# A change to a kernel

A Trainium2 kernel in raw Bass. Each change is traced through the code before it is run; then its result is given, and at the end why.

## The inputs

The reference program's inputs, by name, type and shape:

~~~text
x: float32 [50000, 96]
src: int32 [25000]
dst: int32 [25000]
edge_attr_4: float32 [25000, 4]
L0_gnn_W: float32 [2, 96, 384]
L0_gnn_att_src: float32 [2, 4, 96]
L0_gnn_att_dst: float32 [2, 4, 96]
L0_gnn_bias: float32 [2, 96]
L0_gnn_gamma: float32 [2, 96]
L0_gnn_beta: float32 [2, 96]
L1_gnn_W: float32 [96, 96]
L1_gnn_att_src: float32 [4, 24]
L1_gnn_att_dst: float32 [4, 24]
L1_gnn_bias: float32 [96]
L1_gnn_gamma: float32 [96]
L1_gnn_beta: float32 [96]
L2_gnn_W1: float32 [96, 96]
L2_gnn_b1: float32 [96]
L2_gnn_W2: float32 [96, 96]
L2_gnn_b2: float32 [96]
L3_gnn_W_node: float32 [96, 96]
L3_gnn_b_node: float32 [96]
L3_gnn_g_node: float32 [96]
L3_gnn_beta_node: float32 [96]
L3_gnn_W_edge: float32 [4, 96]
L3_gnn_b_edge: float32 [96]
L3_gnn_g_edge: float32 [96]
L3_gnn_beta_edge: float32 [96]
L3_gnn_W_msg: float32 [288, 96]
L3_gnn_b_msg: float32 [96]
L3_gnn_g_msg: float32 [96]
L3_gnn_beta_msg: float32 [96]
~~~

## The kernel

This version passes the check below. Parts that the changes do not touch are left out, as marked.

~~~python
from contextlib import ExitStack
from dataclasses import dataclass
import concourse.bass as bass
from concourse import mybir
F32 = mybir.dt.float32
I32 = mybir.dt.int32
ALU = mybir.AluOpType
ACT = mybir.ActivationFunctionType
AX = mybir.AxisListType
N = 50000
E = 25000
D = 96
H = 4
DH = D // H
P = 125
NT = N // P
ET = E // P
K = 8
HALF = K // 2
NSTEP = NT // K
ESTEP = ET // K
ROW = D + 2 * H
# ... lines 23 to 29 stand in the diff
WIDE = ROW + 2 * D
NOWHERE = 1 << 20
BIG = 1.0e30
EPS = 1e-5
SLOPE = 0.2
def build(nc, A, out):
# ... lines 36 to 41 left out
        def at(self, count):
            return self.base + count
    def signal(name):
        if name not in signals:
            signals[name] = Signal(name)
        return signals[name]
    class Chain:
        def __init__(self, eng, sig, per, step=0):
            self.eng, self.sig, self.per, self.step, self.k = eng, sig, per, step, 0
        def link(self, ins):
            self.k += 1
            ins.then_inc(self.sig.sem, 1)
            self.eng.wait_ge(self.sig.sem, self.sig.at(self.per * self.step + self.k))
# ... lines 55 to 63 left out
    class Step:
# ... lines 65 to 72 left out
        def turn(self, R):
            return self.c // R if self.i is None else (self.U // R) * self.i + self.c // R
        def after(self, n):
            return self.c >= n
    def pipeline(eng, n, stages, U=2, woven=()):
# ... lines 78 to 101 left out
            beside(c, None, c)
    def dram(name, shape):
        return nc.dram_tensor(name, shape, F32, kind="Internal").ap()
    t_h0 = dram("t_h0", [N, ROW])
# ... lines 106 to 112 stand in the diff
    t_c2 = dram("t_c2", [N + ER, D])
    t_v = dram("t_v", [N + ER, D])
    e_h3 = dram("e_h3", [ER, D])
    e_q = dram("e_q", [E, D])
    d_nf = dram("d_nf", [N, AGG])
    e_rx = dram("e_rx", [ER, 2 * D])
# ... lines 119 to 125 stand in the diff
    def edge_rows(table, step, w=None, tiles=K):
        part = table if table.shape[0] == ER else table[N:N + ER, :]
        v = part.rearrange("(p t) d -> p t d", t=EP)[:, bass.ds(step * K, tiles), :]
        return v if w is None else v[:, :, 0:w] if isinstance(w, int) else v[:, :, w[0]:w[1]]
    def in_two(eng, out, in_, sig):
        for part in (slice(0, WHOLE), slice(WHOLE, P)):
            eng.dma_start(out[part], in_[part]).then_inc(sig.sem, 16)
    def row1(v):
        return v.rearrange("(a d) -> a d", a=1)
    def sbw(name, shape, dt=F32):
        return whole.enter_context(nc.sbuf_tensor(name, shape, dt))
# ... lines 137 to 140 left out
    out_idx = sbw("out_idx", [P, ET], I32)
    fix_idx = sbw("fix_idx", [P, 1], I32)
# ... lines 143 to 149 left out
    keep = sbw("keep", [P, EP])
    count = sbw("count", [P, EP])
    dinv = sbw("dinv", [P, EP])
    place = sbw("place", [P, ET])
# ... lines 154 to 159 left out
    GATHER = bass.IndirectOffsetOnAxis
    def prepare(last_f):
        with ExitStack() as ctx:
            def sb(name, shape, dt=F32):
                return ctx.enter_context(nc.sbuf_tensor(name, shape, dt))
# ... lines 165 to 175 left out
            turned = ctx.enter_context(nc.psum_tensor("turned", [P, 2, P], F32))
            s_ld, s_pool, s_nx = signal("load_a"), signal("pool_chain"), signal("load_b")
            s_dve, s_pe = signal("dve_chain"), signal("pe_done")
            block = ctx.enter_context(nc.Block())
            @block.sync
            def _(sp):
                sp.dma_start(src_idx[:, :], A["src"].rearrange("(p t) -> p t", t=ET)).then_inc(s_ld.sem, 16)
                sp.dma_start(dst_idx[:, :], A["dst"].rearrange("(p t) -> p t", t=ET)).then_inc(s_ld.sem, 16)
                sp.wait_ge(s_pool.sem, s_pool.at(1))
                sp.dma_start(next_i[0:P - 1, :],
                             A["dst"].rearrange("(p t) -> p t", t=ET)[1:P, 0:1],
                             allow_slow_non_contiguous=True).then_inc(s_nx.sem, 16)
# ... lines 188 to 203 left out
            def _(dve):
# ... lines 205 to 227 left out
                dve.wait_ge(s_pe.sem, s_pe.at(1))
# ... lines 229 to 236 left out
            def _(pe):
                pe.wait_ge(s_dve.sem, s_dve.at(14))
                pe.wait_ge(s_pool.sem, s_pool.at(3))
                pe.transpose(turned[:, 0, :], rep[:, 0, :], ident[0:P, 0:P])
                pe.transpose(turned[:, 1, :], rep[:, 1, :], ident[0:P, 0:P]).then_inc(s_pe.sem, 1)
# ... lines 242 to 245 left out
        s_pe.base += 1
    def places(last_f):
        with ExitStack() as ctx:
            def sb(name, shape, dt=F32):
                return ctx.enter_context(nc.sbuf_tensor(name, shape, dt))
            dst_f, one, own = sb("pl_dst", [P, ET]), sb("pl_one", [P, ET]), sb("pl_own", [P, ET])
# ... lines 252 to 258 stand in the diff
                                               signal("dev_ready"), signal("pos_cleared"))
            block = ctx.enter_context(nc.Block())
            @block.gpsimd
            def _(pool):
                pool.iota(own_i[:, :], pattern=[[1, ET]], base=N, channel_multiplier=EP).then_inc(s_pool.sem, 1)
# ... lines 264 to 271 stand in the diff
                c.link(dve.memset(zero[:, :], 0.0))
                dve.memset(keep[:, :], 0.0)
                dve.memset(count[:, :], 0.0)
# ... lines 275 to 282 left out
                c.link(dve.tensor_tensor(keep[:, 0:ET], last_f[:, :], ends_first[:, :], ALU.subtract))
                c.link(dve.tensor_reduce(keep[:, ET:ET + 1], ends_first[:, :], AX.X, ALU.add))
# ... lines 285 to 295 left out
                dve.wait_ge(s_pe.sem, s_pe.at(1))
# ... lines 297 to 301 left out
                dve.tensor_scalar(slot[:, 2:3], own[:, 0:1], float(ET - N), None, ALU.add)
                c.link(dve.tensor_scalar(slot[:, 1:2], slot[:, 0:1], -float(ET + 1), None, ALU.add))
                c.link(dve.tensor_tensor(slot[:, 3:4], slot[:, 1:2], keep[:, ET:ET + 1], ALU.mult))
# ... lines 305 to 307 left out
            def _(pe):
                pe.wait_ge(s_dve.sem, s_dve.at(5))
                pe.matmul(before[:, :], mask_f[:, :], count[:, ET - 1:ET], start=True, stop=True).then_inc(s_pe.sem, 1)
            @block.scalar
            def _(act):
                act.wait_ge(s_dve.sem, s_dve.at(16))
                nc.scalar.activation(dinv[:, :], dinv[:, :], ACT.Sqrt).then_inc(s_dev.sem, 1)
        s_dve.base += 21
# ... lines 316 to 322 stand in the diff
                                    in_offset=GATHER(ap=src_idx[:, t:t + 1], axis=0))\
                .then_inc(sig.sem, 16)
        pool.wait_ge(sig.sem, sig.at(16 * (hi - lo)))
    def indices():
        with ExitStack() as ctx:
            src_f = ctx.enter_context(nc.sbuf_tensor("in_src", [P, ET], F32))
            has = ctx.enter_context(nc.sbuf_tensor("in_has", [P, ET], F32))
            pos = ctx.enter_context(nc.sbuf_tensor("in_pos", [P, NT], F32))
            s_ld, s_dve = signal("load_a"), signal("dve_chain")
            block = ctx.enter_context(nc.Block())
            @block.sync
            def _(sp):
                sp.dma_start(pos[:, :], t_pos[0:N, :].rearrange("(p t) a -> p (t a)", t=NT)).then_inc(s_ld.sem, 16)
            @block.vector
            def _(dve):
                c = Chain(dve, s_dve, 4)
                c.link(dve.tensor_copy(src_f[:, :], src_idx[:, :]))
                dve.tensor_scalar(has[:, :], place[:, :], 0.0, None, ALU.is_gt)
                c.link(dve.tensor_tensor(place[:, :], place[:, :], src_f[:, :], ALU.subtract))
                c.link(dve.tensor_tensor(place[:, :], place[:, :], has[:, :], ALU.mult))
                c.link(dve.tensor_tensor(now_idx[:, :], place[:, :], src_f[:, :], ALU.add))
                c.done()
                dve.wait_ge(s_ld.sem, s_ld.at(16))
                dve.tensor_scalar(alone[:, :], pos[:, :], 0.0, None, ALU.is_equal)
# ... lines 347 to 361 left out
    def bn_coefficients(name, gram, n, gamma, beta, scale, shift, bias=None):
        with ExitStack() as ctx:
# ... lines 364 to 368 left out
            s_var, s_dev, s_pe = signal("var_ready"), signal("dev_ready"), signal("pe_done")
# ... lines 370 to 372 left out
            def _(sp):
                for k, v in [(0, gamma), (1, beta)] + ([(10, bias)] if bias is not None else []):
                    sp.dma_start(col[:, k:k + 1], v.rearrange("(d a) -> d a", a=1),
                                 allow_slow_non_contiguous=True).then_inc(s_ld.sem, 16)
            @block.vector
            def _(dve):
# ... lines 379 to 396 left out
                dve.wait_ge(s_pe.sem, s_pe.at(1))
# ... lines 398 to 401 left out
            def _(act):
                act.wait_ge(s_var.sem, s_var.at(1))
                nc.scalar.activation(col[:, 5:6], col[:, 5:6], ACT.Sqrt, bias=eps_col[0:D, :]).then_inc(s_dev.sem, 1)
            @block.tensor
            def _(pe):
                pe.wait_ge(s_dve.sem, s_dve.at(n_link - 2))
                pe.transpose(wide[:, 0, :], rep[:, 0, :], ident[0:D, 0:D])
                pe.transpose(wide[:, 1, :], rep[:, 1, :], ident[0:D, 0:D]).then_inc(s_pe.sem, 1)
# ... lines 410 to 424 left out
            def _(sp):
                sp.dma_start(w[:, :, :], W.rearrange("c (h d) -> c h d", h=heads)).then_inc(s_ld.sem, 16)
                sp.dma_start(a[:, 0, :, :], a_src.partition_broadcast(D)).then_inc(s_ld.sem, 16)
                sp.dma_start(a[:, 1, :, :], a_dst.partition_broadcast(D)).then_inc(s_ld.sem, 16)
# ... lines 429 to 452 left out
    def node_phase(name, kind, loads, stores, width, weights, gat=None, held=None, bias=None, gamma=None,
# ... lines 454 to 464 left out
        U = 8 if kind in ("first", "layer") or lone else 4
# ... lines 466 to 471 left out
        with ExitStack() as ctx:
            def sb(nm, shape, dt=F32):
                return ctx.enter_context(nc.sbuf_tensor(f"{name}_{nm}", shape, dt))
# ... lines 475 to 489 left out
            R_tmp = 8 if kind == "first" or kind == "layer" and edge else 4
# ... lines 491 to 497 left out
            if kind in ("layer", "gcn", "last"):
                R_mid = 8 if kind == "layer" and edge else 4
                mid = sb("mid", [P, R_mid, K, D])
# ... lines 501 to 508 stand in the diff
            s_in = [[signal(f"load_{c}{r}") for r in range(deeps[j])] for j, c in enumerate("abc"[:len(loads)])]
            s_out = [[signal(f"store_{c}{r}") for r in range(rings[j])] for j, c in enumerate("abcd"[:len(stores)])]
            s_w, s_set, s_front, s_pool = signal("weights"), signal("setup"), signal("front"), signal("pool_ready")
            s_var, s_dev, s_scale = signal("var_ready"), signal("dev_ready"), signal("scale_ready")
            s_var0, s_dev0, s_scale0 = signal("var0_ready"), signal("dev0_ready"), signal("scale0_ready")
            s_norm, s_h, s_tr, s_hT = signal("normed"), signal("h_ready"), signal("turned"), signal("hT_ready")
            s_mm, s_ev, s_ev2 = signal("product_ready"), signal("product_used"), signal("product_used2")
            s_dve, s_dve0, s_pc = signal("dve_chain"), signal("dve_chain0"), signal("pool_chain")
            s_hb, s_gram, s_affine = signal("h_bias"), signal("summed"), signal("affine_ready")
            s_dves, s_dves0 = signal("scale_chain"), signal("scale_chain0")
            used = {"first": s_h, "gat": s_h, "join": s_front, "layer": s_front, "gcn": s_front if lone else s_pool,
# ... lines 520 to 523 left out
            with nc.Block() as setup:
# ... lines 525 to 538 left out
                        sp.wait_ge(s_w.sem, s_w.at(16 * n_w))
                @setup.vector
                def _(dve):
                    dve.memset(hT[:, :, :, :], 1.0)
# ... lines 543 to 550 stand in the diff
            if gat is not None:
                gat_weights(name, wide, *gat)
            x_in = [t[:, :, :, 0:D] for t in ins]
            block = ctx.enter_context(nc.Block())
            def over(v):
                return v[:, :].unsqueeze(1).broadcast_to(W3)
            def dinv_of(t):
                return dinv[:, bass.ds(t.s * K, K)].unsqueeze(2).broadcast_to(W3)
            def aggr_of(t):
                return aggr[:, bass.ds(t.s * K, K), :]
# ... lines 561 to 566 left out
            def arrived(eng, t, which):
                for j in which:
                    sg = s_in[j][t.c % deeps[j]]
                    eng.wait_ge(sg.sem, sg.at(32 * (t.turn(deeps[j]) + 1)))
            def stored(eng, t, j):
                R = rings[j]
                if t.after(R):
                    eng.wait_ge(s_out[j][t.c % R].sem, s_out[j][t.c % R].at(32 * t.turn(R)))
            @block.sync
            def _(sp):
                def load(t, which, used):
                    R = deeps[which[0]]
# ... lines 579 to 581 left out
                    for j in which:
                        table, w = loads[j]
# ... lines 584 to 594 left out
                def store_h(t):
                    if kind == "last" and edge:
                        sp.wait_ge(s_h.sem, s_h.at(t.s + 1))
# ... lines 598 to 611 left out
                for sg in s_out:
                    for r, x in enumerate(sg):
                        sp.wait_ge(x.sem, x.at(32 * len(range(r, NS, len(sg)))))
                woven.sp_end(sp)
            @block.vector
            def _(dve):
                def stream_free(t):
                    stored(dve, t, 0)
                    if t.after(rings[0]):
                        dve.wait_ge(s_h.sem, s_h.at(t.s - rings[0] + 1))
                def front(t):
# ... lines 623 to 625 left out
                    if kind == "gat":
# ... lines 627 to 629 left out
                        dve.scalar_tensor_tensor(buf_h(t)[:, :, 0:D], held[:, bass.ds(t.s * K, K), :], 0.0,
                                                 buf_in(0, t), ALU.max, ALU.add).then_inc(s_h.sem, 1)
# ... lines 632 to 733 left out
            def _(act):
# ... lines 735 to 761 left out
                def relu(t):
                    act.wait_ge(s_front.sem, s_front.at(t.s + 1))
                    nc.scalar.activation(buf_h(t), buf_h(t), ACT.Relu).then_inc(s_h.sem, 1)
                def evacuate(t):
# ... lines 766 to 768 left out
                    nc.scalar.copy(hT[0:D, t.c % R_hT, :, :], pT[:, t.c % R_pT, :, 0:HALF * P]).then_inc(s_hT.sem, 1)
                def back(t):
# ... lines 771 to 778 left out
                    nc.scalar.copy(buf_out(1, t)[:, :, 0:ROW], pO[:, t.b, :, 0:ROW]).then_inc(s_ev2.sem, 1)
# ... lines 780 to 790 left out
            def _(pe):
                def turn(t):
                    pe.wait_ge(s_h.sem, s_h.at(t.s + 1))
                    if t.after(R_pT):
                        pe.wait_ge(s_hT.sem, s_hT.at(t.s + 1 - R_pT))
                    for k in range(K):
                        last = pe.transpose(pT[:, t.c % R_pT, k // HALF, (k % HALF) * P:(k % HALF + 1) * P],
                                            buf_h(t)[:, k, 0:D], ident[0:P, 0:P])
                    last.then_inc(s_tr.sem, 1)
# ... lines 800 to 822 left out
                if kind == "last" and lone:
                    gram_edge(pe, gram, zeros, True)
                both = [(N1, turn), (N1 + to_product, product)]
                pipeline(pe, NS, (both[::-1] if product_first else both)
                         + ([(B + 1, sums_of)] if kind == "last" else []), U)
                if kind == "last" and edge:
                    gram_edge(pe, gram, zeros, False)
# ... lines 830 to 847 stand in the diff
                @block.gpsimd
                def _(pool):
                    woven.pool(pool)
            else:
                @block.gpsimd
                def _(pool):
                    def batch_norm(t):
                        c = Chain(pool, s_pc, 1, t.s)
                        o = held[:, bass.ds(t.s * K, K), :]
                        c.link(pool.tensor_tensor(o, o, over(bn_s), ALU.mult))
                        pool.nop(nofuse=True)
                        pool.tensor_tensor(o, o, over(bn_t), ALU.add).then_inc(s_pool.sem, 1)
                    def add_bias(t):
                        pool.wait_ge(s_h.sem, s_h.at(t.s + 1))
# ... lines 862 to 886 left out
        for sg in s_in + s_out:
# ... lines 888 to 890 left out
        if normed:
            once += [s_var, s_dev, s_scale, s_dves]
            s_dve.base += {"first": 3, "join": 4, "layer": 3, "last": 4}[kind] * NS
# ... lines 894 to 899 left out
        if kind not in ("first", "gat"):
            once += [s_front]
        if kind != "first" and not lone:
            once += [s_pool]
        if kind in ("gat", "join", "layer") or edge:
            once += [s_pc]
        if kind == "last":
            once += [s_gram]
        if kind == "layer":
# ... lines 909 to 915 stand in the diff
            x.base += NS
        woven.count_up()
    def gram_step(pe, gram, x):
        for k in range(K):
            last = pe.matmul(gram, x[:, k, 0:D], x[:, k, 0:AGG], start=False, stop=False)
        return last
    def gram_edge(pe, gram, zeros, start):
        pe.matmul(gram, zeros[:, 0:D], zeros[:, :], start=start, stop=not start)
    def aggregate_phase(name, held, gram, lo, hi):
# ... lines 925 to 965 stand in the diff
                gram_edge(pe, gram, zeros, True)
                def add_up(t):
                    pe.wait_ge(s_h.sem, s_h.at(t.s + 1))
# ... lines 969 to 979 stand in the diff
        for idx, table, ring, w, sig in parts:
            for k in range(K):
                pool.indirect_dma_start(out=ring[:, k, 0:w], out_offset=None, in_=table,
                                        in_offset=GATHER(ap=idx[:, s * K + k:s * K + k + 1], axis=0))\
# ... lines 984 to 991 stand in the diff
            ins = dve.scalar_tensor_tensor(sums[:, b, k, :], prev, same[:, b, k:k + 1], msg[:, k, :],
                                           ALU.mult, ALU.add)
            if k < K - 1:
                chain.link(ins)
            else:
                ins.then_inc(s_m.sem, 1)
# ... lines 998 to 1007 stand in the diff
                pe.matmul(pc[:, :], mask_f[:, :], tail, start=True, stop=True).then_inc(s_pe.sem, 1)
            @block.vector
# ... lines 1010 to 1030 stand in the diff
            def sb(nm, shape):
                return ctx.enter_context(nc.sbuf_tensor(f"{name}_{nm}", shape, F32))
            fw, bw, den = sb("fw", [P, H, ET]), sb("bw", [P, H, ET]), sb("den", [P, H, ET])
            rep, cand = sb("rep", [P, 2, H, P]), sb("cand", [P, 2, H, P])
            ends, carry = sb("ends", [P, 2, H]), sb("carry", [P, 2, H])
            pen_f, pen_b = sb("pen_f", [P, ET]), sb("pen_b", [P, ET])
            turned = ctx.enter_context(nc.psum_tensor(f"{name}_turned", [P, 2, 512], F32))
            summed = ctx.enter_context(nc.psum_tensor(f"{name}_summed", [P, 2, H], F32))
            s_dve, s_pe, s_exp = signal("dve_chain"), signal("pe_done"), signal("act_done")
# ... lines 1040 to 1042 left out
            def _(dve):
# ... lines 1044 to 1059 left out
                dve.wait_ge(s_pe.sem, s_pe.at(1))
# ... lines 1061 to 1074 left out
                dve.wait_ge(s_pe.sem, s_pe.at(2))
# ... lines 1076 to 1084 left out
            def _(act):
                act.wait_ge(s_dve.sem, s_dve.at(9))
                nc.scalar.activation(e, e, ACT.Exp)
                nc.scalar.activation(e_self, e_self, ACT.Exp).then_inc(s_exp.sem, 1)
            @block.tensor
            def _(pe):
                pe.wait_ge(s_dve.sem, s_dve.at(3))
                for j in range(2):
                    for h in range(H):
                        last = pe.transpose(turned[:, j, h * P:(h + 1) * P], rep[:, j, h, :], ident[0:P, 0:P])
                last.then_inc(s_pe.sem, 1)
                pe.wait_ge(s_dve.sem, s_dve.at(11))
                pe.matmul(summed[:, 0, :], mask_f[:, :], ends[:, 0, :], start=True, stop=True)
                pe.matmul(summed[:, 1, :], mask_b[:, :], ends[:, 1, :], start=True, stop=True).then_inc(s_pe.sem, 1)
# ... lines 1099 to 1101 left out
    def gat_edges(name, table, W, with_mlp=False, with_term=False):
        with ExitStack() as outer:
            def sbo(nm, shape, dt=F32):
                return outer.enter_context(nc.sbuf_tensor(f"{name}_{nm}", shape, dt))
            zT = sbo("zT", [D, 2 * ESTEP, HALF * P])
            e, e_self, alpha = sbo("e", [P, H, ET]), sbo("es", [P, H, ET]), sbo("alpha", [P, H, ET])
            with ExitStack() as ctx:
                xs = ctx.enter_context(nc.sbuf_tensor(f"{name}_xs", [P, 2, K, ROW], F32))
                xd = ctx.enter_context(nc.sbuf_tensor(f"{name}_xd", [P, 2, K, ROW], F32))
                s_g = [[signal(f"gather_{c}{b}") for b in range(2)] for c in "ab"]
# ... lines 1112 to 1119 left out
                def _(pool):
                    for s in range(ESTEP):
                        b = s % 2
                        if s >= 2:
                            pool.wait_ge(s_used.sem, s_used.at(s - 1))
                        gather_step(pool, s, [(src_idx, table, xs[:, b], ROW, s_g[0][b]),
                                              (dst_idx, table, xd[:, b], ROW, s_g[1][b])])
                if mlp is not None:
                    @block.sync
                    def _(sp):
                        mlp.load(sp)
                if term is not None:
                    @block.sync
                    def _(sp):
                        term.load(sp)
                        pipeline(sp, ESTEP, [(1, term.store)])
                        term.stored(sp)
                @block.vector
                def _(dve):
# ... lines 1139 to 1142 left out
                    def body(s, b, q, first):
                        for sg in s_g:
                            dve.wait_ge(sg[b].sem, sg[b].at(16 * K * (q + 1)))
# ... lines 1146 to 1159 left out
                def _(pe):
                    def turn(t):
                        pe.wait_ge(s_used.sem, s_used.at(t.s + 1))
                        if t.after(2):
                            pe.wait_ge(s_hT.sem, s_hT.at(t.s - 1))
                        for k in range(K):
                            last = pe.transpose(pT[:, t.b, k // HALF, (k % HALF) * P:(k % HALF + 1) * P],
                                                zr[:, t.b, k, :], ident[0:P, 0:P])
                        last.then_inc(s_tr.sem, 1)
# ... lines 1169 to 1177 left out
                def _(act):
                    def keep(t):
                        act.wait_ge(s_tr.sem, s_tr.at(t.s + 1))
                        nc.scalar.copy(zT[:, bass.ds(2 * t.s, 2), :],
                                       pT[:, t.b, :, 0:HALF * P]).then_inc(s_hT.sem, 1)
# ... lines 1183 to 1186 left out
                    pipeline(act, ESTEP, [(0, keep)] + ([(0, mlp.features)] if mlp is not None else [])
# ... lines 1188 to 1195 left out
                term.count_up()
            for sg in s_g:
                sg[0].base += 16 * K * ((ESTEP + 1) // 2)
# ... lines 1199 to 1210 stand in the diff
                s_zc, s_tr, s_hT, s_mm = signal("h_ready"), signal("turned"), signal("hT_ready"), signal("product_ready")
                s_ev, s_w, s_al, s_part = signal("product_used"), signal("weights"), signal("front"), signal("normed")
                zc = sb("zc", [D, 2, 2, HALF * P])
                w = sb("w", [D, H * D])
                pY = ctx.enter_context(nc.psum_tensor(f"{name}_pY", [P, K, 512], F32))
# ... lines 1216 to 1218 left out
                def _(pool):
                    for s in range(ESTEP):
                        pool.wait_ge(s_m.sem, s_m.at(s + 1))
                        scatter_step(pool, sums[:, s % 2], s_sc[s % 2], s)
                    pool.wait_ge(s_sc[0].sem, s_sc[0].at(16 * K * ((ESTEP + 1) // 2)))
# ... lines 1224 to 1230 stand in the diff
                        at = bass.ds(t.s * K, K)
                        dve.tensor_copy(al[:, t.b, :, :], alpha[:, :, at].rearrange("p h k -> p k h"))
                        dve.tensor_copy(same[:, t.c % 4, :], same_f[:, at]).then_inc(s_al.sem, 1)
                    def one_sum(c, t, k):
                        if k == 0:
                            if t.after(1):
                                dve.wait_ge(s_m.sem, s_m.at(t.s))
                            if t.after(2):
# ... lines 1239 to 1241 left out
                        prev = sums[:, t.b, k - 1, :] if k else sums[:, 1 - t.b, K - 1, :]
                        ins = dve.scalar_tensor_tensor(sums[:, t.b, k, :], prev, same[:, t.c % 4, k:k + 1],
                                                       msg[:, t.b, k, :], ALU.mult, ALU.add)
# ... lines 1245 to 1284 left out
                def _(sp):
                    sp.dma_start(w[:, :], W).then_inc(s_w.sem, 16)
                @block.scalar
                def _(act):
                    act.wait_ge(s_set.sem, s_set.at(1))
                    def fetch(t):
                        if t.after(2):
                            act.wait_ge(s_mm.sem, s_mm.at(2 * (t.s - 1)))
                        nc.scalar.copy(zc[:, t.b], zT[:, bass.ds(2 * t.s, 2), :]).then_inc(s_zc.sem, 1)
# ... lines 1294 to 1345 left out
    def close_first(name, rows_, heads):
        with ExitStack() as ctx:
            pc = ctx.enter_context(nc.psum_tensor(f"{name}_pc", [P, D], F32))
            s_pe, s_dve = signal("pe_done"), signal("dve_chain")
            block = ctx.enter_context(nc.Block())
            @block.tensor
            def _(pe):
                pe.matmul(pc[:, :], mask_f[:, :], rows_[:, ET - 1, :], start=True, stop=True).then_inc(s_pe.sem, 1)
            @block.vector
            def _(dve):
                dve.tensor_reduce(rows_[:, ET, :], heads[:, :, :].rearrange("p k d -> p d k"), AX.X, ALU.add)\
                    .then_inc(s_dve.sem, 1)
                dve.wait_ge(s_dve.sem, s_dve.at(1))
                dve.wait_ge(s_pe.sem, s_pe.at(1))
                dve.tensor_tensor(rows_[:, ET, :], rows_[:, ET, :], pc[:, :], ALU.add)
        s_pe.base += 1
        s_dve.base += 1
    def gather_beside(ctx, name, table, rows_, heads):
        gate = ctx.enter_context(nc.sbuf_tensor(f"{name}_gate", [P, 2, K], F32))
        part = ctx.enter_context(nc.sbuf_tensor(f"{name}_part", [P, K, D], F32))
        s_g, s_run = [signal(f"gather_{c}{b}") for c in "ab" for b in range(2)], signal("run_chain")
        links = 1 + K + 2
        def pool_(pool):
            for t in range(ET):
                r = t // K % 4
                if t % K == 0 and t >= 4 * K:
                    pool.wait_ge(s_g[r].sem, s_g[r].at(16 * K * (t // K // 4)))
                pool.indirect_dma_start(out=rows_[:, t, :], out_offset=None, in_=table,
                                        in_offset=GATHER(ap=now_idx[:, t:t + 1], axis=0)).then_inc(s_g[r].sem, 16)
        def dve_(dve):
            def sums(t):
                c = Chain(dve, s_run, links, t.s)
                dve.wait_ge(s_g[t.c % 4].sem, s_g[t.c % 4].at(16 * K * (t.turn(4) + 1)))
# ... lines 1379 to 1387 left out
    def rows_beside(ctx, name, rows_, e, e_self):
        xs = ctx.enter_context(nc.sbuf_tensor(f"{name}_xs", [P, 2, K, WIDE], F32))
        xd = ctx.enter_context(nc.sbuf_tensor(f"{name}_xd", [P, 2, K, WIDE], F32))
        s_g = [[signal(f"gather_{c}{b}") for b in range(2)] for c in "ab"]
        s_used, s_pad = signal("inputs_used"), signal("pad_stored")
        s_own = [signal(f"own_store_{b}") for b in range(2)]
        def pool_(pool):
            for s in range(ESTEP):
# ... lines 1396 to 1401 left out
                for idx, ring, sig in ((src_idx, xs, s_g[0][b]), (dst_idx, xd, s_g[1][b])):
                    for k in range(K):
                        pool.indirect_dma_start(out=ring[:, b, k, :], out_offset=None, in_=t_g,
                                                in_offset=GATHER(ap=idx[:, s * K + k:s * K + k + 1], axis=0))\
                            .then_inc(sig.sem, 16)
        def dve_(dve):
            def take(t):
                for sg in s_g:
                    dve.wait_ge(sg[t.b].sem, sg[t.b].at(16 * K * (t.q + 1)))
                at = bass.ds(t.s * K, K)
                own, other = xd[:, t.b], xs[:, t.b]
                dve.tensor_tensor(rows_[:, at, :], other[:, :, 0:D], own[:, :, 0:D], ALU.subtract)
                dve.tensor_tensor(e[:, :, at], other[:, :, D:D + H].rearrange("p k h -> p h k"),
                                  own[:, :, D + H:ROW].rearrange("p k h -> p h k"), ALU.add)
                dve.tensor_tensor(e_self[:, :, at], own[:, :, D:D + H].rearrange("p k h -> p h k"),
                                  own[:, :, D + H:ROW].rearrange("p k h -> p h k"), ALU.add).then_inc(s_used.sem, 1)
            return [(0, ESTEP, take)]
        def sp_(sp):
            def store(t):
                sp.wait_ge(s_g[1][t.b].sem, s_g[1][t.b].at(16 * K * (t.q + 1)))
# ... lines 1422 to 1438 left out
    def weighted_sums(name, rows_, alpha, heads):
        CH = 5
# ... lines 1441 to 1468 left out
            def _(pool):
                for h in range(H):
                    pool.wait_ge(s_sum.sem, s_sum.at(h + 1))
                    if h >= 2:
                        pool.wait_ge(s_got.sem, s_got.at(h - 1))
                    pool.tensor_tensor(ended[:, h % 2], rows_[:, 0:ET, h * DH:(h + 1) * DH],
                                       tail_first[:, :].unsqueeze(2).broadcast_to([P, ET, DH]), ALU.mult)\
                        .then_inc(s_end.sem, 1)
# ... lines 1477 to 1480 left out
    class EdgeMlp:
        def __init__(self, ctx, name, wmsg):
            def sb(nm, shape, dt=F32):
                return ctx.enter_context(nc.sbuf_tensor(f"{name}_{nm}", shape, dt))
# ... lines 1485 to 1500 left out
            s_pe, s_set, s_acc = signal("mlp_done"), signal("mlp_setup"), signal("squared")
            def load(sp):
# ... lines 1503 to 1509 left out
                sp.dma_start(bm[D:AGG, :], row1(A["L3_gnn_b_msg"])).then_inc(s_ld.sem, 16)
            def prepare_shift(dve):
                dve.memset(shift[:, :], 0.0).then_inc(s_set.sem, 1)
            def coefficients(dve):
# ... lines 1514 to 1527 left out
                dve.wait_ge(s_pe.sem, s_pe.at(1))
# ... lines 1529 to 1532 left out
            def features(t):
                act = nc.scalar
                act.copy(now[:, t.b], attr[:, bass.ds(t.s * K, K), :]).then_inc(s_now.sem, 1)
                for h in range(2):
# ... lines 1537 to 1539 left out
                    act.copy(aT[:, h, :], pT[:, 0:HALF * P]).then_inc(s_hT.sem, 1)
                for h in range(2):
# ... lines 1542 to 1544 left out
                    act.activation(r[:, h, :], pY[0:D, h, 0:HALF * P], ACT.Relu, bias=cols[:, 0:1],
                                   accum_out=acc[:, 0, bass.ds(2 * t.s + h, 1)]).then_inc(s_ev.sem, 1)
                    act.wait_ge(s_ev.sem, s_ev.at(2 * t.s + h + 1))
                    act.activation(r2[:, :], r[:, h, :], ACT.Square,
                                   accum_out=acc[:, 1, bass.ds(2 * t.s + h, 1)]).then_inc(s_acc.sem, 1)
# ... lines 1550 to 1568 left out
            def shift_product(pe):
                pe.wait_ge(s_dve.sem, s_dve.at(8))
                pe.matmul(pC, shift[:, :], wraw[:, :], start=True, stop=True).then_inc(s_pe.sem, 1)
# ... lines 1572 to 1583 left out
    class EdgeTerm:
        def __init__(self, ctx, name, wmsg):
            def sb(nm, shape, dt=F32):
                return ctx.enter_context(nc.sbuf_tensor(f"{name}_{nm}", shape, dt))
# ... lines 1588 to 1591 left out
            be = sb("be", [D, 1])
# ... lines 1593 to 1599 left out
            def load(sp):
# ... lines 1601 to 1617 left out
            def features(t):
                act = nc.scalar
                act.copy(now[:, t.b], attr[:, bass.ds(t.s * K, K), :]).then_inc(s_now.sem, 1)
                for j in range(2):
                    act.wait_ge(s_ta.sem, s_ta.at(2 * t.s + j + 1))
                    act.copy(aT[:, j, :], pA[0:4, 0:HALF * P]).then_inc(s_aT.sem, 1)
# ... lines 1624 to 1634 left out
            def turn(t):
# ... lines 1636 to 1664 left out
            self.load, self.store, self.stored, self.prepare, self.wait_loads = load, store, stored, prepare, wait_loads
# ... lines 1666 to 1671 left out
    def message_edges(name, gram, rows_, heads):
        CH = 5
        CW = ET // CH
        R = 8
        with ExitStack() as ctx:
            def sb(nm, shape, dt=F32):
                return ctx.enter_context(nc.sbuf_tensor(f"{name}_{nm}", shape, dt))
# ... lines 1679 to 1681 left out
            msg = sb("msg", [P, 2, K, AGG])
            zeros = sb("zeros", [P, AGG])
# ... lines 1684 to 1686 left out
            first, after = sb("first", [P, D]), sb("after", [P, D])
# ... lines 1688 to 1694 left out
            s_g = [signal(f"gather_{c}{b}") for c in "ab" for b in range(2)]
            s_q, s_h = [signal(f"load_c{r}") for r in range(4)], [signal(f"own_load_{j}") for j in range(CH)]
# ... lines 1697 to 1701 left out
            s_relu, s_st = signal("normed"), signal("summed")
            links = 1 + K + 2
            with nc.Block() as block:
                @block.sync
                def _(sp):
# ... lines 1707 to 1719 left out
                    def load(t):
# ... lines 1721 to 1733 left out
                def _(pool):
                    pool.wait_ge(s_first.sem, s_first.at(32))
                    pool.nop(nofuse=True)
                    pool.indirect_dma_start(out=e_h3, out_offset=GATHER(ap=end_idx[:, :], axis=0), in_=first[:, :],
                                            in_offset=None).then_inc(s_end.sem, 16)
                    def gather(t):
                        if t.after(R):
                            pool.wait_ge(s_pre.sem, s_pre.at(t.s - R + 1))
                        for k in range(K):
                            at = t.s * K + k
                            pool.indirect_dma_start(out=x[:, t.s % R, k, :], out_offset=None, in_=t_v,
                                                    in_offset=GATHER(ap=now_idx[:, at:at + 1], axis=0))\
                                .then_inc(s_g[t.s % 4].sem, 16)
                    def add(t):
                        r = t.s % 4
                        pool.wait_ge(s_g[r].sem, s_g[r].at(16 * K * (t.s // 4 + 1)))
                        pool.wait_ge(s_q[r].sem, s_q[r].at(32 * (t.s // 4 + 1)))
                        pool.tensor_tensor(x[:, t.s % R], x[:, t.s % R], q[:, r], ALU.add).then_inc(s_x.sem, 1)
                    written_out(ESTEP, [(0, gather), (1, add)])
                @block.vector
                def _(dve):
# ... lines 1755 to 1768 left out
                    for j in range(CH):
                        at = slice(j * CW, (j + 1) * CW)
                        dve.wait_ge(s_h[j].sem, s_h[j].at(32))
# ... lines 1772 to 1775 left out
                    dve.tensor_copy(after[:, :], pN[:, :]).then_inc(s_mask.sem, 1)
# ... lines 1777 to 1781 left out
                    def sum_up(t):
                        dve.wait_ge(s_mm.sem, s_mm.at(t.s + 1))
                        dve.wait_ge(s_x.sem, s_x.at(t.s + 1))
                        if t.after(2):
                            dve.wait_ge(s_st.sem, s_st.at(t.s - 1))
# ... lines 1787 to 1800 left out
                def _(act):
                    act.wait_ge(s_set.sem, s_set.at(1))
                    def rows_back(t):
# ... lines 1804 to 1806 left out
                        nc.scalar.copy(xT[:, t.b], pX[:, t.b, :, 0:HALF * P]).then_inc(s_xT.sem, 1)
                    def relu(t):
                        act.wait_ge(s_pre.sem, s_pre.at(t.s + 1))
                        nc.scalar.activation(msg[:, t.b, :, 0:D], msg[:, t.b, :, 0:D], ACT.Relu).then_inc(s_relu.sem, 1)
                    written_out(ESTEP, [(0, rows_back), (1, relu)])
                @block.tensor
                def _(pe):
# ... lines 1814 to 1816 left out
                    pe.matmul(pN[:, :], pick[:, :], first[:, :], start=True, stop=True).then_inc(s_next.sem, 1)
                    pe.wait_ge(s_w.sem, s_w.at(16))
                    pe.wait_ge(s_spread.sem, s_spread.at(1))
                    def turn(t):
                        if t.after(2):
                            pe.wait_ge(s_xT.sem, s_xT.at(t.s - 1))
                        for k in range(K):
                            last = pe.transpose(pX[:, t.b, k // HALF, (k % HALF) * P:(k % HALF + 1) * P],
                                                rows_[:, t.s * K + k, :], ident[0:P, 0:P])
                        last.then_inc(s_tx.sem, 1)
# ... lines 1827 to 1835 left out
                    def total(t):
                        pe.wait_ge(s_relu.sem, s_relu.at(t.s + 1))
                        gram_step(pe, gram, msg[:, t.b]).then_inc(s_st.sem, 1)
# ... lines 1839 to 1857 left out
    def final_rows(name, rows_):
        with ExitStack() as ctx:
            def sb(nm, shape, dt=F32):
                return ctx.enter_context(nc.sbuf_tensor(f"{name}_{nm}", shape, dt))
# ... lines 1862 to 1865 left out
            with nc.Block() as block:
                @block.sync
                def _(sp):
                    for s in range(ES):
                        r = s % 4
                        if s >= 4:
                            sp.wait_ge(s_out[r].sem, s_out[r].at(16 * K * (s // 4)))
                            sp.nop(nofuse=True)
                        in_two(sp, x[:, r], edge_rows(e_xc, s), s_in[0][r])
                        in_two(sp, c[:, r], edge_rows(e_nf, s), s_in[1][r])
                @block.vector
                def _(dve):
                    for s in range(ES):
                        r = s % 4
                        chain = Chain(dve, s_dve, 3, s)
                        for sg in s_in:
                            dve.wait_ge(sg[r].sem, sg[r].at(32 * (s // 4 + 1)))
# ... lines 1883 to 1917 left out
    for layer in range(2):
        with ExitStack() as ctx:
            held = in_sbuf(ctx, f"held{layer}", [P, NT, D])
# ... lines 1921 to 2001 left out
~~~

## The check

Each version is built for the chip and then run in the instruction-level simulator with its race detector on. The run must end, and the outputs must be finite and agree with the reference within bounds. A version can fail by a data race, a semaphore race, a deadlock, NaN or inf, wrong values, a read of memory that it has not written, or a refusal by the build. The simulator fills memory that was never written with NaN and refuses most reads of bytes that still belong to an earlier tile.

## Change 1, to the kernel above

~~~diff
--- before.py
+++ after.py
@@ -23,7 +23,6 @@
 AGG = D + 1
 SPARE = 2 * K * P
 WHOLE = P // 16 * 16
-CLEAR = (N + SPARE) // P // 16
 EP = ET + K
 ES = EP // K
 ER = P * EP
@@ -106,7 +105,7 @@
     t_x1 = dram("t_x1", [N, ROW])
     t_g = dram("t_g", [N, WIDE])
     t_pos = dram("t_pos", [N + SPARE, 1])
-    d_y = dram("d_y", [N, D])
+    d_y = dram("d_y", [N + SPARE, D])
     d_xb = dram("d_xb", [N, D])
     d_xc = dram("d_xc", [N, D])
     t_c1 = dram("t_c1", [N + ER, D])
@@ -119,7 +118,6 @@
     e_xb = dram("e_xb", [ER, D])
     e_xc = dram("e_xc", [ER, D])
     e_nf = dram("e_nf", [ER, AGG])
-    t_agg = dram("t_agg", [N + SPARE, AGG])
     def rows(table, step, w=None, tiles=K):
         v = table[0:N, :].rearrange("(p t) d -> p t d", t=NT)[:, bass.ds(step * tiles, tiles), :]
         return v if w is None else v[:, :, 0:w] if isinstance(w, int) else v[:, :, w[0]:w[1]]
@@ -252,7 +250,7 @@
             own_i, off = sb("pl_own_i", [P, ET], I32), sb("pl_off", [P, ET])
             first_seg, ends_first = sb("pl_first", [P, ET]), sb("pl_ends", [P, ET])
             away, fin = sb("pl_away", [P, ET + 1]), sb("pl_fin", [P, ET + 1])
-            zero = sb("pl_zero", [P, (N + SPARE) // P])
+            zero = sb("pl_zero", [P, max((N + SPARE) // P, SPARE // P * D)])
             slot = sb("pl_slot", [P, 4])
             before = ctx.enter_context(nc.psum_tensor("pl_before", [P, 1], F32))
             s_dve, s_pool, s_pe, s_dev, s_z = (signal("dve_chain"), signal("pool_chain"), signal("pe_done"),
@@ -264,8 +262,10 @@
             @block.sync
             def _(sp):
                 sp.wait_ge(s_dve.sem, s_dve.at(1))
-                sp.dma_start(t_pos.rearrange("(p t) a -> p (t a)", p=P), zero[:, :]).then_inc(s_z.sem, 16)
-                sp.wait_ge(s_z.sem, s_z.at(16))
+                sp.dma_start(t_pos.rearrange("(p t) a -> p (t a)", p=P), zero[:, 0:(N + SPARE) // P]).then_inc(s_z.sem, 16)
+                sp.dma_start(d_y[N:N + SPARE, :].rearrange("(p t) d -> p (t d)", p=P), zero[:, 0:SPARE // P * D])\
+                    .then_inc(s_z.sem, 16)
+                sp.wait_ge(s_z.sem, s_z.at(32))
             @block.vector
             def _(dve):
                 c = Chain(dve, s_dve, 21)
@@ -316,7 +316,7 @@
         s_pool.base += 1
         s_pe.base += 1
         s_dev.base += 1
-        s_z.base += 16
+        s_z.base += 32
     def gather_places(pool, sig, lo, hi):
         for t in range(lo, hi):
             pool.indirect_dma_start(out=place[:, t:t + 1], out_offset=None, in_=t_pos,
@@ -501,8 +501,7 @@
             if kind == "last":
                 zeros = sb("zeros", [P, AGG])
             if kind == "first":
-                blank = sb("blank", [P, 2, CLEAR * AGG])
-                s_clear, s_placed = signal("cleared"), [signal(f"scatter_{b}") for b in range(2)]
+                s_placed = [signal(f"scatter_{b}") for b in range(2)]
             pT = ctx.enter_context(nc.psum_tensor(f"{name}_pT", [D, R_pT, 2, 512], F32))
             pO = ctx.enter_context(nc.psum_tensor(f"{name}_pO", [P, 2, HALF, 256] if kind == "last" else [P, 2, K, 128],
                                                   F32))
@@ -543,8 +542,6 @@
                     if kind == "last":
                         dve.memset(outs[2][:, :, :, :], 1.0)
                         dve.memset(zeros[:, :], 0.0)
-                    if kind == "first":
-                        dve.memset(blank[:, :, :], 0.0)
                     dve.memset(wide[:, :], 0.0).then_inc(s_set.sem, 1)
             s_set.base += 1
             s_w.base += 16 * n_w
@@ -830,18 +827,12 @@
             if kind == "first":
                 @block.gpsimd
                 def _(pool):
-                    table = t_agg.rearrange("(p t) d -> p (t d)", t=(N + SPARE) // P)
-                    w = 2 * CLEAR * AGG
-                    for c in range(8):
-                        pool.dma_start(table[:, c * w:(c + 1) * w].rearrange("p (a w) -> p a w", a=2),
-                                       blank[:, :, :]).then_inc(s_clear.sem, 16)
-                        for t in range(c * ET // 8, (c + 1) * ET // 8):
-                            sg = s_placed[t // K % 2]
-                            if t % K == 0 and t >= 2 * K:
-                                pool.wait_ge(sg.sem, sg.at(16 * K * (t // K // 2)))
-                            pool.indirect_dma_start(out=t_pos, out_offset=GATHER(ap=out_idx[:, t:t + 1], axis=0),
-                                                    in_=place[:, t:t + 1], in_offset=None).then_inc(sg.sem, 16)
-                    pool.wait_ge(s_clear.sem, s_clear.at(16 * 8))
+                    for t in range(ET):
+                        sg = s_placed[t // K % 2]
+                        if t % K == 0 and t >= 2 * K:
+                            pool.wait_ge(sg.sem, sg.at(16 * K * (t // K // 2)))
+                        pool.indirect_dma_start(out=t_pos, out_offset=GATHER(ap=out_idx[:, t:t + 1], axis=0),
+                                                in_=place[:, t:t + 1], in_offset=None).then_inc(sg.sem, 16)
                     for b in range(2):
                         pool.wait_ge(s_placed[b].sem, s_placed[b].at(16 * K * len(range(b, ESTEP, 2))))
             elif lone:
@@ -909,7 +900,6 @@
             once += [s_var0, s_dev0, s_scale0, s_norm, s_dves0, s_affine]
             s_dve0.base += 3 * NS
         if kind == "first":
-            s_clear.base += 16 * 8
             for b in range(2):
                 s_placed[b].base += 16 * K * len(range(b, ESTEP, 2))
         for x in once:
@@ -925,41 +915,32 @@
         with ExitStack() as ctx:
             c = ctx.enter_context(nc.sbuf_tensor(f"{name}_c", [P, 4, K, AGG], F32))
             zeros = ctx.enter_context(nc.sbuf_tensor(f"{name}_zeros", [P, AGG], F32))
-            s_y = [signal(f"store_a{b}") for b in range(4)]
-            s_c = [signal(f"store_b{b}") for b in range(4)]
-            s_h, s_st, s_z, s_cp = signal("h_ready"), signal("summed"), signal("setup"), signal("pool_ready")
+            s_y = [signal(f"held_load_{r}") for r in range(8)]
+            s_h, s_st, s_z = signal("h_ready"), signal("summed"), signal("setup")
             s_pos = signal("placed")
             block = ctx.enter_context(nc.Block())
             @block.sync
             def _(sp):
                 def load(t):
-                    if t.after(4):
-                        sp.wait_ge(s_cp.sem, s_cp.at(t.s - 3))
+                    if t.after(8):
+                        sp.wait_ge(s_h.sem, s_h.at(t.s - 7))
                         sp.nop(nofuse=True)
-                        sp.wait_ge(s_st.sem, s_st.at(t.s - 3))
-                        sp.nop(nofuse=True)
-                    in_two(sp, held[:, bass.ds(t.s * K, K), :], rows(d_y, t.s), s_y[t.c % 4])
-                    in_two(sp, c[:, t.c % 4], rows(t_agg, t.s), s_c[t.c % 4])
-                pipeline(sp, NSTEP, [(0, load)], 4)
+                    in_two(sp, held[:, bass.ds(t.s * K, K), :], rows(d_y, t.s), s_y[t.c % 8])
+                pipeline(sp, NSTEP, [(0, load)], 8)
             @block.vector
             def _(dve):
-                dve.memset(zeros[:, :], 0.0).then_inc(s_z.sem, 1)
-                def add(t):
-                    dve.wait_ge(s_y[t.c % 4].sem, s_y[t.c % 4].at(32 * (t.turn(4) + 1)))
-                    dve.wait_ge(s_c[t.c % 4].sem, s_c[t.c % 4].at(32 * (t.turn(4) + 1)))
-                    dve.memset(c[:, t.c % 4, :, D], 1.0)
-                    dve.tensor_tensor(c[:, t.c % 4, :, 0:D], c[:, t.c % 4, :, 0:D], held[:, bass.ds(t.s * K, K), :],
-                                      ALU.add).then_inc(s_h.sem, 1)
-                pipeline(dve, NSTEP, [(0, add)], 4)
+                dve.memset(zeros[:, :], 0.0)
+                dve.memset(c[:, :, :, :], 1.0).then_inc(s_z.sem, 1)
+                dve.wait_ge(s_z.sem, s_z.at(1))
+                def take(t):
+                    dve.wait_ge(s_y[t.c % 8].sem, s_y[t.c % 8].at(32 * (t.turn(8) + 1)))
+                    if t.after(4):
+                        dve.wait_ge(s_st.sem, s_st.at(t.s - 3))
+                    dve.tensor_copy(c[:, t.c % 4, :, 0:D], held[:, bass.ds(t.s * K, K), :]).then_inc(s_h.sem, 1)
+                pipeline(dve, NSTEP, [(0, take)], 8)
             @block.gpsimd
             def _(pool):
                 gather_places(pool, s_pos, lo, hi)
-            @block.scalar
-            def _(act):
-                def keep(t):
-                    act.wait_ge(s_h.sem, s_h.at(t.s + 1))
-                    nc.scalar.copy(held[:, bass.ds(t.s * K, K), :], c[:, t.c % 4, :, 0:D]).then_inc(s_cp.sem, 1)
-                pipeline(act, NSTEP, [(0, keep)], 4)
             @block.tensor
             def _(pe):
                 pe.wait_ge(s_z.sem, s_z.at(1))
@@ -969,11 +950,10 @@
                     gram_step(pe, gram, c[:, t.c % 4]).then_inc(s_st.sem, 1)
                 pipeline(pe, NSTEP, [(0, add_up)], 4)
                 gram_edge(pe, gram, zeros, False)
-        for sg in s_y, s_c:
-            for r, x in enumerate(sg):
-                x.base += 32 * len(range(r, NSTEP, 4))
+        for r, x in enumerate(s_y):
+            x.base += 32 * len(range(r, NSTEP, 8))
         s_z.base += 1
-        for x in (s_h, s_st, s_cp):
+        for x in (s_h, s_st):
             x.base += NSTEP
         s_pos.base += 16 * (hi - lo)
     def gather_step(pool, s, parts):
@@ -984,8 +964,8 @@
                     .then_inc(sig.sem, 16)
     def scatter_step(pool, sums, sig, s):
         for k in range(K):
-            pool.indirect_dma_start(out=t_agg, out_offset=GATHER(ap=out_idx[:, s * K + k:s * K + k + 1], axis=0),
-                                    in_=sums[:, k, :], in_offset=None).then_inc(sig.sem, 16)
+            pool.indirect_dma_start(out=d_y, out_offset=GATHER(ap=out_idx[:, s * K + k:s * K + k + 1], axis=0),
+                                    in_=sums[:, k, :], in_offset=None, compute_op=ALU.add).then_inc(sig.sem, 16)
     def run_sums(dve, chain, s, b, ks, sums, same, msg, s_m):
         for k in ks:
             prev = sums[:, b, k - 1, :] if k else sums[:, 1 - b, K - 1, :]
@@ -998,10 +978,9 @@
                 dve.wait_ge(s_m.sem, s_m.at(s + 1))
     def close_segments(name, tail):
         with ExitStack() as ctx:
-            carry = ctx.enter_context(nc.sbuf_tensor(f"{name}_before", [P, AGG], F32))
-            row = ctx.enter_context(nc.sbuf_tensor(f"{name}_row", [P, 2, AGG], F32))
-            pc = ctx.enter_context(nc.psum_tensor(f"{name}_pc", [P, AGG], F32))
-            s_pe, s_dve, s_g, s_s = signal("pe_done"), signal("dve_chain"), signal("gather_a0"), signal("scatter_0")
+            carry = ctx.enter_context(nc.sbuf_tensor(f"{name}_before", [P, D], F32))
+            pc = ctx.enter_context(nc.psum_tensor(f"{name}_pc", [P, D], F32))
+            s_pe, s_dve, s_s = signal("pe_done"), signal("dve_chain"), signal("scatter_0")
             block = ctx.enter_context(nc.Block())
             @block.tensor
             def _(pe):
@@ -1010,21 +989,15 @@
             def _(dve):
                 dve.wait_ge(s_pe.sem, s_pe.at(1))
                 dve.tensor_copy(carry[:, :], pc[:, :]).then_inc(s_dve.sem, 1)
-                dve.wait_ge(s_g.sem, s_g.at(16))
-                dve.wait_ge(s_dve.sem, s_dve.at(1))
-                dve.tensor_tensor(row[:, 1, :], row[:, 0, :], carry[:, :], ALU.add).then_inc(s_dve.sem, 1)
             @block.gpsimd
             def _(pool):
-                pool.indirect_dma_start(out=row[:, 0, :], out_offset=None, in_=t_agg,
-                                        in_offset=GATHER(ap=fix_idx[:, :], axis=0)).then_inc(s_g.sem, 16)
-                pool.wait_ge(s_dve.sem, s_dve.at(2))
+                pool.wait_ge(s_dve.sem, s_dve.at(1))
                 pool.nop(nofuse=True)
-                pool.indirect_dma_start(out=t_agg, out_offset=GATHER(ap=fix_idx[:, :], axis=0), in_=row[:, 1, :],
-                                        in_offset=None).then_inc(s_s.sem, 16)
+                pool.indirect_dma_start(out=d_y, out_offset=GATHER(ap=fix_idx[:, :], axis=0), in_=carry[:, :],
+                                        in_offset=None, compute_op=ALU.add).then_inc(s_s.sem, 16)
                 pool.wait_ge(s_s.sem, s_s.at(16))
         s_pe.base += 1
-        s_dve.base += 2
-        s_g.base += 16
+        s_dve.base += 1
         s_s.base += 16
     def softmax(name, e, e_self, alpha, factor):
         with ExitStack() as ctx:
@@ -1199,12 +1172,12 @@
                 sg[1].base += 16 * K * (ESTEP // 2)
             s_used.base += ESTEP
             softmax(name, e[:, :, :], e_self[:, :, :], alpha[:, :, :], 1.0 / H)
-            sums = sbo("sums", [P, 2, K, AGG])
+            sums = sbo("sums", [P, 2, K, D])
             with ExitStack() as ctx:
                 def sb(nm, shape, dt=F32):
                     return ctx.enter_context(nc.sbuf_tensor(f"{name}_{nm}", shape, dt))
                 al = sb("al", [P, 2, K, H])
-                msg = sb("msg", [P, 2, K, AGG])
+                msg = sb("msg", [P, 2, K, D])
                 same = sb("same", [P, 4, K])
                 s_sc = [signal(f"scatter_{b}") for b in range(2)]
                 s_dve, s_m, s_set = signal("dve_chain"), signal("sums_ready"), signal("setup")
@@ -1224,7 +1197,6 @@
                     pool.wait_ge(s_sc[1].sem, s_sc[1].at(16 * K * (ESTEP // 2)))
                 @block.vector
                 def _(dve):
-                    dve.memset(msg[:, :, :, :], 1.0)
                     dve.memset(sums[:, :, :, :], 0.0).then_inc(s_set.sem, 1)
                     dve.wait_ge(s_set.sem, s_set.at(1))
                     def gates(t):
~~~

### Trace

1. The diff, in order.
- `CLEAR` goes. `d_y` grows from [50000, 96] to [52000, 96]. `t_agg` [52000, 97] goes.
- `places`: `zero` widens, a second DMA zeroes `d_y[N:N+SPARE]`, and `s_z` counts 32.
- `node_phase` "first": `blank`, `s_clear` and the clearing DMAs go; the scatter of `place` becomes one loop over `ET`.
- `aggregate_phase`: `held` is loaded straight from `d_y` with eight semaphores `held_load_r`. DVE copies into ring `c` (4 slots); the ScalarE block goes.
- `scatter_step`: destination `d_y`, with `compute_op=ALU.add`.
- `close_segments`: the gather goes, and `carry` is accumulated by `fix_idx`.
- `gat_edges`: `sums` and `msg` are D wide, and the memset of `msg` goes.

2. Shapes in `places`. (N+SPARE)//P = 52000/125 = 416, and SPARE//P*D = 16*96 = 1536, so `zero` is [125, 1536]. The first DMA takes 416 columns and `t_pos` has 416 per partition. The second views 2000 rows as 125 x 16 x 96 = 1536 columns. The memset of all of `zero` is link 1, and SP waits `s_dve.at(1)`. Two DMAs share `s_z`, but the only wait is for the total, 32, and `s_z.base += 32` matches. Growth is 1120 x 4 = 4480 bytes in a scope whose printed tiles are mostly 200 elements wide. This closes.

3. Other users of `d_y`. `rows` slices `table[0:N, :]`, so the longer table gives the same view. `edge_rows` chooses by shape, ER = 125*208 = 26000 against 52000, and no printed line gives it `d_y`.

4. The "first" loop. Before, c in 0..7 covered t = 25c..25c+24, which is 0..199; now `range(ET)` is 0..199. At t=16 the wait is for `s_placed[0]` at 128, the eight DMAs of step 0; at t=192, step 24, slot 0, it is 16*8*12 = 1536, twelve earlier uses. The final waits are 13 and 12 uses, as the bases add. The lost clear served only `t_agg`. `s_clear` has no printed wait or base line left.

5. Does an accumulate read unwritten DRAM? Rows N..N+1999 are zeroed in `places`. Rows below N are added to whatever `d_y` holds, so they must be stored before `gat_edges`. The calls are left out. The printed algebra helps: the old aggregate formed `t_agg + d_y`, so `d_y` is the node's own term and the edge part the addend. `node_phase` ends its SP block by waiting for every store at `32 * len(range(r, NS, len(sg)))`, so a store phase placed earlier has landed. Printed lines do not prove which phase stores `d_y`; this remains the exposed point.

6. Does layer 1 accumulate on layer 0's sum? The old scatter overwrote. The old aggregate in each layer also had to read a fresh `d_y`, so a per-layer store was already needed, and it resets rows 0..N-1. Spare rows keep growing, but the aggregate loads `rows(d_y, ...)`, which stops at N. Their values stay finite.

7. Can two accumulates hit one row at once? The Trainium skill's DMA page says a repeated index within one DMA, or another access to the same bytes in flight, loses additions. A real destination row is written only at the last edge of its run, with the first edge of the next partition compared through `next_i`, so it should occur once per pass. Other edges go to spare rows. Their formula is left out, but SPARE = 2*K*P = 2000 is exactly one row per partition for each column of two steps. The printed `place` scatter, which keeps up to two steps in flight, needs the same uniqueness.

8. Spare reuse by step s+2. Pool waits `s_m.at(s + 1)` before scattering step s. The sum of step s reuses buffer `sums[:, t.b]`, guarded under `if t.after(2):`, whose body (1239-1241) is left out; reuse of a buffer still being read by step s-2's scatter would already be unsafe there. With that order, the scatter of s follows completion of s-2. At the end Pool waits `s_sc[0]` at 128*13 and `s_sc[1]` at 128*12, covering all 25 steps.

9. `close_segments`. PE makes `pc` and increments `s_pe`; DVE waits 1, copies into `carry`, increments `s_dve`; Pool waits 1 and accumulates. This touches rows that `scatter_step` accumulated, and those were awaited in step 8. `fix_idx` names the row that a partition's first run ends in; only one partition holds that end. The old read-add-write gave the same sum: row + carry. `s_dve.base` is now 1, for one increment; `s_g` has neither an increment nor a base. `pc` [P, D] matches a D-wide `tail` sliced from `sums`.

10. Engine legality. Accumulate during DMA is SWDGE only by the skill, and both calls are on Pool. Source and destination are F32, and DRAM is a destination DMA can reach. Row width is 96 on both sides: `sums[:, k, :]`, `carry` and `d_y`.

11. Removed memset of `msg`. It served column 96, the count. Now `msg` has columns 0..95 only. The writers of those are left out, but their lines are unchanged and the heads' sum fills D columns. `sums` is still zeroed, so `sums[:, 1, K-1, :]` read at step 0 is defined.

12. `aggregate_phase` loads. NSTEP = 50. Steps 0..7 load freely. At t=8 SP waits `s_h.at(1)`, meaning the take of step 0 is done, and that take had waited for `s_y[0]` at 32. So semaphore 0 is not raised again until its wait has passed. Step 8: turn(8) = 1, wait 64. Step 49: slot 1, turn 6, wait 224. Bases add 7*32 for r = 0,1 and 6*32 for the others, matching 50 steps. Each destination slice of `held` is distinct, so no overwrite.

13. Ring `c`. DVE at t=4 waits `s_st.at(1)`, the gram step of 0; at t=49 it waits 46, steps 0..45, and slot 1 was last used by step 45. PE waits `s_h.at(t.s + 1)`. Column 96 is set to 1 by the memset of all of `c`, awaited by DVE before its copies and by PE through `s_z`. `zeros` is memset earlier on DVE, whose queue the skill calls strict FIFO, with the increment on the later memset.

14. Does the cross-wait cycle? SP needs takes 8 behind, DVE needs PE 4 behind, PE needs DVE at the same step. No edge points forward. With U=8 on SP and DVE and U=4 on PE, `c % 4` and `c % 8` agree with s. U=8 and 50 steps already occur in `node_phase`.

15. Lost ScalarE block. Its wait `s_cp` guarded `c` against reloading by DMA; `c` now has no DMA writer. `held` is written by DMA and every load is awaited by DVE before the block ends. `s_cp` leaves the base list too.

16. Weighing. All printed semaphore counts balance. The riskiest access is the accumulate into `d_y`; it rests on the two-step spare area with its zeroing DMA and on the final `s_sc` waits before `close_segments`. The residual risk is the unseen call order or index formula. The forecast is a pass.

Verdict before the run: it passes the check (chance of passing: 80 in 100).

### Result

The version passed the check. It also gave the right result on a Trainium2 chip.

## Why change 1 passed

A near version failed with a semaphore race:

~~~text
SemaphoreRace: DVE (I-6258) waits for semaphore $113 store_a0 >= 256, which can be met by SP (I-6159) (incremented it to 240), SP (I-6160) (incremented it to 256) and also by SP (I-6167) (incremented it to 272), SP (I-6168) (incremented it to 288): on hardware the wait may pass after either.
~~~

From that version to this one:

~~~diff
--- before.py
+++ after.py
@@ -916,5 +916,5 @@
             c = ctx.enter_context(nc.sbuf_tensor(f"{name}_c", [P, 4, K, AGG], F32))
             zeros = ctx.enter_context(nc.sbuf_tensor(f"{name}_zeros", [P, AGG], F32))
-            s_y = [signal(f"store_a{b}") for b in range(4)]
+            s_y = [signal(f"held_load_{r}") for r in range(8)]
             s_h, s_st, s_z = signal("h_ready"), signal("summed"), signal("setup")
             s_pos = signal("placed")
@@ -923,6 +923,9 @@
             def _(sp):
                 def load(t):
-                    in_two(sp, held[:, bass.ds(t.s * K, K), :], rows(d_y, t.s), s_y[t.c % 4])
-                pipeline(sp, NSTEP, [(0, load)], 4)
+                    if t.after(8):
+                        sp.wait_ge(s_h.sem, s_h.at(t.s - 7))
+                        sp.nop(nofuse=True)
+                    in_two(sp, held[:, bass.ds(t.s * K, K), :], rows(d_y, t.s), s_y[t.c % 8])
+                pipeline(sp, NSTEP, [(0, load)], 8)
             @block.vector
             def _(dve):
@@ -931,9 +934,9 @@
                 dve.wait_ge(s_z.sem, s_z.at(1))
                 def take(t):
-                    dve.wait_ge(s_y[t.c % 4].sem, s_y[t.c % 4].at(32 * (t.turn(4) + 1)))
+                    dve.wait_ge(s_y[t.c % 8].sem, s_y[t.c % 8].at(32 * (t.turn(8) + 1)))
                     if t.after(4):
                         dve.wait_ge(s_st.sem, s_st.at(t.s - 3))
                     dve.tensor_copy(c[:, t.c % 4, :, 0:D], held[:, bass.ds(t.s * K, K), :]).then_inc(s_h.sem, 1)
-                pipeline(dve, NSTEP, [(0, take)], 4)
+                pipeline(dve, NSTEP, [(0, take)], 8)
             @block.gpsimd
             def _(pool):
@@ -949,5 +952,5 @@
                 gram_edge(pe, gram, zeros, False)
         for r, x in enumerate(s_y):
-            x.base += 32 * len(range(r, NSTEP, 4))
+            x.base += 32 * len(range(r, NSTEP, 8))
         s_z.base += 1
         for x in (s_h, s_st):
~~~

The most fragile place was the reload path in `aggregate_phase`. Every `load` writes a distinct slice of `held`, so no buffer reuse asks for a wait; the semaphores do. In the near version `load` had no wait and used `s_y[t.c % 4]`. Its message fits that: DVE waits for `store_a0 >= 256`, met by I-6159 and I-6160 (240, 256), but also by I-6167 and I-6168 (272, 288). The second pair lies eight ids on: likely four steps of two DMAs, so the next load on that semaphore.

The deciding rule is in the message (the wait "may pass after either") and in the Trainium skill's DMA page: when DMAs in flight share a semaphore, early engine completions of the later one can fill the count before the earlier has landed. Here the two halves of one `in_two` share a semaphore safely, since only their total is awaited.

This version waits `s_h.at(t.s - 7)` before step t.s loads. That increment comes from the `take` eight steps back, which already waited on the same `s_y[t.c % 8]`. So the earlier wait has passed before the semaphore rises again. The kernel before the change had the same protection through `s_cp.at(t.s - 3)` and `s_st.at(t.s - 3)` with four semaphores. A ring of eight without the gate is not run.

The trace in hindsight. Step 12 decided it: at t=8 SP waits `s_h.at(1)`, the wait whose absence the near run shows. Its counts hold: 224 at step 49, seven uses for slots 0 and 1, six for the others. Step 16 ranked the accumulate as riskiest; the near version shows a closer danger in the loads.

Steps 5 to 9 and 11 rest partly on left-out lines: the call order, the index formulas, the reuse guard of `sums` and the writers of `msg`. Step 14's "50 steps already occur in `node_phase`" also does, since `NS` is not printed. The pass in the check and on the chip settles these doubts for the tested input: `d_y` held its base rows and no addition was visibly lost.

To carry over. When a change removes the waits before repeated DMA loads, check that each semaphore's next increment is ordered after the consumer's previous wait on it, or after the increments that this wait counted, even if every load writes different bytes.
